# A change to a kernel

A Trainium2 kernel in raw Bass. Each change is traced through the code before it is run; then its result is given, and at the end why.

## The inputs

From the reference program:

~~~python
kernel_name = 'mk_recurrent_d1_jaxref_r8_9c4b99'
~~~

The reference program's inputs, by name, type and shape:

~~~text
L0_attn_u: float32 [2, 1024, 512]
L0_attn_Lambda_ri: float32 [64, 2]
L0_attn_p_ri: float32 [64, 2]
L0_attn_q_ri: float32 [64, 2]
L0_attn_Vc_ri: float32 [64, 64, 2]
L0_attn_Ct_ri: float32 [1, 64, 2]
L0_attn_Bp: float32 [64, 1]
L0_attn_D: float32 [1]
L0_attn_log_step: float32 [1]
L0_ffn_w1: float32 [1376, 512]
L0_ffn_w3: float32 [1376, 512]
L0_ffn_w2: float32 [512, 1376]
L0_ffn_lora_A1: float32 [16, 512]
L0_ffn_lora_B1: float32 [1376, 16]
L0_ffn_lora_A3: float32 [16, 512]
L0_ffn_lora_B3: float32 [1376, 16]
L0_ffn_lora_A2: float32 [16, 1376]
L0_ffn_lora_B2: float32 [512, 16]
~~~

## The kernel

This version passes the check below. Parts that the changes do not touch are left out, as marked.

~~~python
from contextlib import ExitStack
import numpy as np
import concourse.bass as bass
from concourse import mybir
ALU = mybir.AluOpType
ACT = mybir.ActivationFunctionType
F32 = mybir.dt.float32
F32R = mybir.dt.float32r
P = 128
D = 512
HID = 1376
R = 16
LORA_SCALE = 2.0
ROWS = 2048
NS = 64
BLK = 512
NBLK = ROWS // BLK
RT = BLK // P
DC = D // P
HT = (HID + P - 1) // P
EPS = 1e-5
COS, MASK, SIGN, MINUS_HALF, EULER, MINUS_ONE, EPSILON, EYE = 0, 4, 6, 7, 9, 10, 14, 16
MINUS_LOG_STEP, TWO_OVER_STEP, MINUS_RE, MINUS_IM = 0, 1, 2, 3
def hs(j):
    return min(P, HID - j * P)
PAIRED_FROM = 3
def group(t):
    if t < PAIRED_FROM:
        return t, hs(t)
    t0 = t - (t - PAIRED_FROM) % 2
    return t0, hs(t0) + hs(t0 + 1)
def group_end(t):
    return t if t < PAIRED_FROM else group(t)[0] + 1
def part_chunks(t):
    if t < PAIRED_FROM:
        return range(DC)
    h = t - group(t)[0]
    return range(h * DC // 2, (h + 1) * DC // 2)
def part_cols(t):
    return len(part_chunks(t)) * group(t)[1]
LINE = 256
def tile_units(t0):
    return -(-group(t0)[1] * 4 // LINE) * LINE // 4
def w13_starts():
    at, top = {}, 0
    for t0 in sorted({group(t)[0] for t in range(HT)}):
        for kind in (1, 3):
            at[kind, t0] = top
            top += 2 * DC * tile_units(t0) * 4
    return at, top
W13_AT, W13_BYTES = w13_starts()
PART_AT = [sum(part_cols(u) for u in range(t)) for t in range(HT)]
ST_COLS = 2 * D + HID
MV_COLS = 2 * HID + D
LORA_COLS = ST_COLS + MV_COLS
A_COL = {1: 0, 3: D, 2: 2 * D}
B_COL = {1: ST_COLS, 3: ST_COLS + HID, 2: ST_COLS + 2 * HID}
FIRST_COLS = {1: 2 * D, 3: 2 * D + 2 * P, 2: 2 * D + 5 * P}
LORA_FIRST = 3 * D + 5 * P
LANES_ST, LANES_MV = ST_COLS * R // P, MV_COLS * R // P
STACK = ((1, 0), (0, 1), (0, 0))
STACK_STEP = P // R
PLAIN = {1: 1, 3: 1, 2: 0}
A_FIRST = {1: 0, 3: D, 2: 2 * D + 4 * P}
FOLD_FIRST = [(1, 0), (3, 0), (1, 1), (3, 1), (2, 0)]
def folds(place, j):
    if j == 0 or j == HT - 1:
        return []
    if j == 1:
        return {"gate": [(1, 2)], "up": [(3, 2), (1, 3)], "down": [(2, 1), (3, 3)]}[place]
    if place == "down":
        return [(2, j)] if j < HT - 2 else [(2, HT - 2), (2, HT - 1)]
    return [(1 if place == "gate" else 3, j + 2)] if j < HT - 2 else []
FOLDS = FOLD_FIRST + [f for j in range(HT) for p in ("gate", "up", "down") for f in folds(p, j)]
FOLD_NO = {f: n for n, f in enumerate(FOLDS)}
POOL_LO = [(3, 1), (1, 3), (3, 3), (3, 4)]
DVE_LO = [f for f in FOLDS if f not in POOL_LO]
NORM_AT_FIRST = {(HT - 1, "up"): (0,), (HT - 1, "down"): (1,), "out": (2, 3)}
SPLIT_AT_FIRST = {(HT - 1, "down"): (0,), "out": (1, 2, 3)}
NORM_AT = {(5, "down"): (0,), (6, "down"): (1,), (7, "down"): (2,), (8, "down"): (3,), "out": ()}
SPLIT_AT = {(6, "down"): (0,), (7, "down"): (1,), (8, "down"): (2,), (9, "down"): (3,), "out": ()}
MOMENTS_AT_FIRST = {(4, "down"): (0,), (5, "down"): (1,), (6, "down"): (2, 3)}
MOMENTS_AT = {(r, "down"): (r,) for r in range(RT)}
RECIPROCAL_AT = [(2, "down"), (3, "down")]
KAPPA_AT, KROW_AT = (5, "gate"), (6, "down")
TOEPLITZ_AT = (8, "up")
# ... lines 87 to 96 left out
def spare_table():
    table, count = {}, [0, 0]
    for n, use in enumerate(spare_uses()):
        table[use] = (n % 2, count[n % 2])
        count[n % 2] += 1
    for c in (0, 1):
        table["conv", 0, c] = (c, count[c])
    return table
SPARE = spare_table()
def spare(b, use, first):
    if first:
        return SPARE[use]
    bank, n = SPARE["conv", 0, use[2]]
    return bank, n + b
def s4_constants():
    L = D
# ... lines 113 to 115 left out
    half = np.pi * l / L
# ... lines 117 to 121 left out
    powers = np.tile([-0.5, -0.5, np.e, -1.0, -1.0, -1.0, -1.0, EPS, EPS], (P, 1))
# ... lines 123 to 129 left out
def build(nc, x, xT, w1, w3, w2, lora, lora_st, lora_mv, s4_lanes, s4_vc, s4_bp, s4_scalars, trig, lanes, dft, outT):
    ctx = ExitStack()
    with ctx:
        base = (nc.sbuf_base + 63) // 64 * 64
        def at(name, shape, off, dt=F32):
            return nc.alloc_sbuf_tensor_at(name, shape, dt, offset=base + off)
        top = [0]
        def put(name, shape, dt=F32, line=32):
            off = (top[0] + line - 1) // line * line
            top[0] = off + int(np.prod(shape[1:])) * 4
            return at(name, shape, off, dt)
# ... lines 141 to 149 left out
        xn_off = top[0]
        xn = put("xn", [P, RT, D])
        g = put("g", [P, BLK])
        tz = put("tz", [P, D])
        lane_c = put("lane_c", [P, EYE + P])
        lane_d = put("lane_d", [P, 8])
        stats = put("stats", [P, 2, 6])
        moments = put("moments", [P, 4, 2])
        scales = put("scales", [P, 2, RT])
        bp_sb = put("bp_sb", [NS, 1])
        scal = put("scal", [P, 2])
        small = put("small", [P, 4])
        bvec = put("bvec", [P, 2])
        vmat = put("vmat", [P, 8])
        vtmp = put("vtmp", [P, 16])
        kap = put("kap", [P, 4, 8])
        cplx = put("cplx", [P, 12, 4])
        coef = put("coef", [P, 4])
        assert base + top[0] <= nc.sbuf_usable_end
        xnt = at("normal_rows", [P, 2, 2, DC, BLK], xt_off)
        raw = at("raw", [P, 6, BLK], xt_off + 2 * DC * BLK * 4)
        lr = at("lora_first", [R, LORA_FIRST], W13_AT[1, 7])
        spread = at("lora_spread", [P, LANES_ST + LANES_MV], W13_AT[3, 3])
        spread_hl = at("lora_spread_split", [P, 2, LANES_ST + LANES_MV], W13_AT[1, 5], F32R)
        s4_tile = 5
        top[0] = w2f_off + s4_tile * 2 * D * 4
        trig_sb = put("trig_sb", [P, 2, D])
        den_re = put("den_re", [P, D])
# ... lines 178 to 193 left out
        k_dram = nc.dram_tensor("k_scratch", [P, P + D], F32, kind="Internal")
        scales_dram = nc.dram_tensor("scales_scratch", [2, BLK], F32, kind="Internal")
        def bank(name):
            return ctx.enter_context(nc.psum_tensor(name, [P, BLK], F32))
        h1, h3 = bank("h1"), bank("h3")
# ... lines 199 to 201 left out
        OUT_ORDER = (3, 2, 1, 0)
        def sem(name):
            return ctx.enter_context(nc.semaphore(name))
        x_in = [sem(f"x_in{i}") for i in range(RT)]
        rows_in = [sem(f"rows_in{i}") for i in range(2)]
        raw_in = [sem(f"raw_in{i}") for i in range(6)]
        lora_in, const_in = sem("lora_in"), sem("const_in")
        spread_in, stack_in, stack_cleared = sem("spread_in"), sem("stack_in"), sem("stack_cleared")
        s4_in, bvec_in, dft_in = sem("s4_in"), sem("bvec_in"), sem("dft_in")
        res0_in, res_in = sem("res0_in"), sem("res_in")
        scale_rows_in, tz_in = sem("scale_rows_in"), sem("tz_in")
        out_done, scales_stored, k_stored = sem("out_done"), sem("scales_stored"), sem("k_stored")
        stats_done, stats_seen, moments_ready = sem("stats_done"), sem("stats_seen"), sem("moments_ready")
        eps_added, rstd_ready, shift_step, shift_ready = map(sem, ("eps_added", "rstd_ready", "shift_step", "shift_ready"))
        xn_ready, xt_turned = sem("xn_ready"), sem("xt_turned")
        scaled, normed = sem("scaled"), sem("normed")
        xhi_done, xlo_done = sem("xhi_done"), sem("xlo_done")
        fold_ready, fold_added, whi_done = sem("fold_ready"), sem("fold_added"), sem("whi_done")
        wlo_done, wlo_pool = sem("wlo_done"), sem("wlo_pool")
        spread_hi, spread_lo = sem("spread_hi"), sem("spread_lo")
        spare_free = [sem("spare_free0"), sem("spare_free1")]
        h1_ready, h3_ready, silu_done, g_done = map(sem, ("h1_ready", "h3_ready", "silu_done", "g_done"))
        ghi_done, glo_done, g_used = map(sem, ("ghi_done", "glo_done", "g_used"))
        g_cleared, table_loaded = sem("g_cleared"), sem("table_loaded")
        conv_ready, f_ready, gate_done, conv_used, res_done = map(
            sem, ("conv_ready", "f_ready", "gate_done", "conv_used", "res_done"))
        small_ready, den_ready, mag_ready, inv_ready, res_ready = map(
            sem, ("small_ready", "den_ready", "mag_ready", "inv_ready", "res_ready"))
# ... lines 230 to 235 left out
        def w13_tile(kind, j, hl):
            t0 = group(j)[0]
            n = DC * tile_units(t0)
            s = W13_AT[kind, t0] // 4 + hl * n
            u = (j - t0) * P
            return w13[:, s:s + n].rearrange("p (c u) -> p c u", c=DC)[:, :, u:u + P]
        def folded(kind, j, hl):
            if kind == 2:
                return w2f[0:hs(j), j, hl, :]
            t0, units = group(j)
            n = DC * tile_units(t0)
            s = W13_AT[kind, t0] // 4 + hl * n
            chunks = part_chunks(j)
            return w13[:, s:s + n].rearrange("p (c u) -> p c u", c=DC)[:, chunks[0]:chunks[-1] + 1, 0:units]
        def raw_slot(kind, j):
            return (kind - 1) * 2 + j % 2
        def raw_tile(kind, j):
            s = raw_slot(kind, j)
            if kind == 2:
                return raw[0:hs(j), s, :]
            return raw[:, s, 0:part_cols(j)].rearrange("p (c u) -> p c u", u=group(j)[1])
        def fold_cols(kind, j):
            return D if kind == 2 else part_cols(j)
        def wait_split(eng, kind, j):
            if (kind, j) in POOL_LO:
                eng.wait_ge(wlo_pool, POOL_LO.index((kind, j)) + 1)
            else:
                eng.wait_ge(wlo_done, DVE_LO.index((kind, j)) + 1)
        def resid(par, c):
            return xres[:, bass.ds(par * half_res + c * BLK, BLK)]
        def row_tile(b, r):
            if isinstance(b, int) and b < 2:
                return (xn, rows_1)[b][:, r, :]
            return rows_next[:, r % 2, :]
        def wait_residual(eng, b):
            if isinstance(b, int) and b == 0:
                eng.wait_ge(res0_in, 16)
            else:
                eng.wait_ge(res_in, 16 * b)
        def wait_group(eng, kind, j):
            for t in range(group(j)[0], group_end(j) + 1):
                wait_split(eng, kind, t)
        block = ctx.enter_context(nc.Block())
        @block.sync
        def _(sync):
            def load_rows(b, pair):
                src = x[bass.ds(b * BLK, BLK), :].rearrange("(p r) d -> p r d", r=RT)[:, 2 * pair:2 * pair + 2, :]
                if isinstance(b, int) and b < 2:
                    dst = rows_1[:, 2 * pair:2 * pair + 2, :]
                else:
                    sync.wait_ge(stats_done, b * RT + 2 * pair)
                    dst = rows_next[:, :, :]
                sync.dma_start(dst, src).then_inc(rows_in[pair], 16)
            def spread_scales(b):
                sync.wait_ge(shift_ready, (b + 1) * (RT // 2))
                sync.dma_start(scales_dram[:, :].rearrange("k (p r) -> p k r", r=RT), scales[:, :, :]) \
                    .then_inc(scales_stored, 16)
                sync.wait_ge(scales_stored, 16 * b)
                row = bass.AP(tensor=scales_dram, offset=0, ap=[[0, P], [BLK, 2], [1, BLK]])
                sync.dma_start(scale_rows[:, :, :], row).then_inc(scale_rows_in, 16)
            def load_raw(kind, j):
                if j >= 2:
                    wait_split(sync, kind, j - 2)
                if kind == 2:
                    src = w2[j * P:j * P + hs(j), :]
                else:
                    src = (w1 if kind == 1 else w3)[:, PART_AT[j]:PART_AT[j] + part_cols(j)]
                s = raw_slot(kind, j)
                dst = raw[0:hs(j), s, :] if kind == 2 else raw[:, s, 0:part_cols(j)]
                sync.dma_start(dst, src).then_inc(raw_in[s], 16)
            def load_residual(b, par):
                dst = xres[:, bass.ds(par * half_res, DC * BLK)].rearrange("p (c r) -> p c r", c=DC)
                src = xT[:, :, bass.ds(b * BLK, BLK)]
                sync.dma_start(dst, src).then_inc(res0_in if isinstance(b, int) and b == 0 else res_in, 16)
            def store(b, par):
                for n, c in enumerate(OUT_ORDER):
                    sync.wait_ge(res_done, b * DC + n + 1)
                    sync.dma_start(outT[c * P:(c + 1) * P, bass.ds(b * BLK, BLK)], resid(par, c)).then_inc(out_done, 16)
            def load_tile(r):
                sync.dma_start(xn[:, r, :], x[r * P:(r + 1) * P, :]).then_inc(x_in[r], 16)
            load_tile(0)
            sync.dma_start(lr[:, :], lora).then_inc(lora_in, 16)
            load_tile(1)
            sync.dma_start(lane_c[:, :], lanes).then_inc(const_in, 16)
            load_raw(1, 0)
            load_tile(2)
            load_tile(3)
            load_raw(3, 0)
            sync.dma_start(spread[:, 0:LANES_ST], lora_st).then_inc(spread_in, 16)
            sync.dma_start(spread[:, LANES_ST:LANES_ST + LANES_MV], lora_mv).then_inc(spread_in, 16)
            for kind, j in FOLD_FIRST[2:]:
                load_raw(kind, j)
            sync.dma_start(lane_d[:, :], s4_lanes).then_inc(s4_in, 16)
            sync.dma_start(scal[:, :], s4_scalars.to_broadcast([P, 2])).then_inc(s4_in, 16)
# ... lines 330 to 334 left out
            sync.wait_ge(spread_lo, 1)
            sync.wait_ge(stack_cleared, 2)
            for n, (st, mv) in enumerate(STACK):
                for hl, cols, lane_cols in ((st, slice(0, ST_COLS), slice(0, LANES_ST)),
                                            (mv, slice(ST_COLS, LORA_COLS), slice(LANES_ST, LANES_ST + LANES_MV))):
                    sync.dma_start(lst[n:P:STACK_STEP, cols].bitcast(F32).rearrange("r (k c) -> r k c", k=P // R),
                                   spread_hl[:, hl, lane_cols].bitcast(F32)).then_inc(stack_in, 16)
            early = [(1, 2), (3, 2), (1, 3), (3, 3)]
            for kind, j in early:
# ... lines 344 to 349 left out
            load_rows(1, 1)
            sync.wait_ge(xt_turned, RT)
            load_residual(1, 1)
            for kind, j in later[6:]:
# ... lines 354 to 368 left out
        def _(act):
            def fold_hi(kind, j):
                act.wait_ge(fold_added, FOLD_NO[kind, j] + 1)
                if (kind, j) == (1, rows_tile):
                    act.wait_ge(stats_done, 2 * RT)
                nc.scalar.copy(folded(kind, j, 0), raw_tile(kind, j)).then_inc(whi_done, 1)
            def rows_hi(r):
                act.wait_ge(xt_turned, r + 1)
                nc.scalar.copy(xt[:, 0, 0, :, r * P:(r + 1) * P],
                               f[r][:, :].rearrange("p (c u) -> p c u", c=DC)).then_inc(xhi_done, 1)
            def next_hi(b, c, par):
                act.wait_ge(normed, (b - 1) * DC + c + 1)
                nc.scalar.copy(xt[:, par, 0, c, :], xnt[:, par, 1, c, :]).then_inc(xhi_done, 1)
            def hidden(b, j):
                t = b * HT + j
                act.wait_ge(h1_ready, t + 1)
                if not (isinstance(b, int) and t == 0):
                    act.wait_ge(glo_done, t)
                nc.scalar.activation(g[:, :], h1[:, :], ACT.Silu).then_inc(silu_done, 1)
            def hidden_hi(b, j):
                t = b * HT + j
                act.wait_ge(g_done, t + 1)
                if j > 0:
                    act.wait_ge(g_used, b * (HT - 1) + j)
                elif not isinstance(b, int) or b > 0:
                    act.wait_ge(f_ready, b * DC)
                nc.scalar.copy(ghl[:, 0, :], g[:, :]).then_inc(ghi_done, 1)
            def rows_norm(r):
                act.wait_ge(shift_ready, r // 2 + 1)
                nc.scalar.activation(xn[:, r, :], xn[:, r, :], ACT.Identity, bias=scales[:, 1, r:r + 1],
                                     scale=scales[:, 0, r:r + 1]).then_inc(xn_ready, 1)
            def out_gate(b):
                for n, c in enumerate(OUT_ORDER):
                    e = b * DC + n
                    act.wait_ge(f_ready, e + 1)
                    if n >= 2 or not isinstance(b, int) or b > 0:
                        act.wait_ge(res_done, e - 1)
                    nc.scalar.activation(gate[:, n % 2, :], f[c][:, :], ACT.Silu).then_inc(gate_done, 1)
            def body(b, par_next, first, last):
                norm_at = NORM_AT_FIRST if first else NORM_AT
                for j in range(HT):
                    for place in ("gate", "up", "down"):
                        if place == "gate" and not (first and j == 0):
                            hidden(b, j)
                        if first:
                            for kind, t in folds(place, j):
                                fold_hi(kind, t)
                        if place == "up":
                            hidden_hi(b, j)
                        for c in () if last else norm_at.get((j, place), ()):
                            next_hi(b + 1, c, par_next)
                        if first and (j, place) == (1, "gate"):
                            act.wait_ge(s4_in, 16 * 3)
                            act.wait_ge(small_ready, 1)
                            for out, trig_row, n in ((den_re, 1, MINUS_RE), (den_im, 1, MINUS_IM), (res, 0, TWO_OVER_STEP)):
                                nc.scalar.activation(out[:, :], trig_sb[:, trig_row, :], ACT.Identity,
                                                     scale=small[:, n:n + 1]).then_inc(den_ready, 1)
                        if first and (j, place) == KAPPA_AT:
                            act.wait_ge(kappa_ready, 1)
                            nc.scalar.copy(kap[:, :, :], sp[SPARE[("kappa",)][0]][:, 0:32].rearrange("p (c k) -> p c k", c=4)) \
                                .then_inc(kappa_copied, 1)
                            act.wait_ge(kappa_copied, 1)
                            act.sem_inc(spare_free[SPARE[("kappa",)][0]], 1)
                        if first and (j, place) == KROW_AT:
                            act.wait_ge(krow_ready, 1)
                            nc.scalar.copy(even_odd[:, :, :],
                                           sp[SPARE[("krow",)][0]][:, :].rearrange("p (a t) -> p a t", a=2)) \
                                .then_inc(krow_copied, 1)
                            act.wait_ge(krow_copied, 1)
                            act.sem_inc(spare_free[SPARE[("krow",)][0]], 1)
                        if first and (j, place) == TOEPLITZ_AT:
                            act.wait_ge(tz_in, 16)
                            nc.scalar.copy(tzs[:, 0, :], tz[:, :]).then_inc(tz_hi, 1)
                for c in () if last else norm_at["out"]:
                    next_hi(b + 1, c, par_next)
                out_gate(b)
            act.wait_ge(g_cleared, 1)
            nc.scalar.activation(g[:, P:P + 1], g[:, 0:1], ACT.Silu).then_inc(table_loaded, 1)
            nc.scalar.copy(lst[:, ST_COLS:LORA_COLS], g[:, 0:1].to_broadcast([P, MV_COLS])).then_inc(stack_cleared, 1)
            rows_norm(0)
            rows_norm(1)
            fold_hi(1, 0)
            rows_hi(0)
            rows_hi(1)
            rows_norm(2)
            rows_norm(3)
            fold_hi(3, 0)
            rows_hi(2)
            rows_hi(3)
            act.wait_ge(spread_in, 32)
            nc.scalar.copy(spread_hl[:, 0, :], spread[:, :]).then_inc(spread_hi, 1)
            fold_hi(1, 1)
            hidden(0, 0)
            fold_hi(3, 1)
            fold_hi(2, 0)
            act.wait_ge(b_ready, 1)
            nc.scalar.copy(bvec[:, :], sp[SPARE[("B",)][0]][:, 0:2]).then_inc(b_copied, 1)
            act.wait_ge(b_copied, 1)
            act.sem_inc(spare_free[SPARE[("B",)][0]], 1)
            body(0, 1, True, False)
            with act.Fori(1, NBLK - 1) as b:
                body(b, (b + 1) % 2, False, False)
            body(NBLK - 1, None, False, True)
        @block.vector
        def _(dve):
            def fold_add(kind, j):
                n = FOLD_NO[kind, j]
                bk = SPARE["fold", (kind, j)][0]
                dve.wait_ge(raw_in[raw_slot(kind, j)], 16 * (j // 2 + 1))
                dve.wait_ge(fold_ready, n + 1)
                rt = raw_tile(kind, j)
                low = sp[bk][0:rt.shape[0], 0:fold_cols(kind, j)]
                if kind != 2:
                    low = low.rearrange("p (c u) -> p c u", u=group(j)[1])
                nc.vector.scalar_tensor_tensor(out=rt, in0=low,
                                               scalar=LORA_SCALE, in1=rt, op0=ALU.mult, op1=ALU.add) \
                    .then_inc(fold_added, 1)
                dve.wait_ge(fold_added, n + 1)
                dve.sem_inc(spare_free[bk], 1)
            def fold_lo(kind, j):
                if (kind, j) in POOL_LO:
                    return
                dve.wait_ge(whi_done, FOLD_NO[kind, j] + 1)
                nc.vector.tensor_tensor(folded(kind, j, 1), raw_tile(kind, j), folded(kind, j, 0).bitcast(F32),
                                        ALU.subtract).then_inc(wlo_done, 1)
            def rows_moments(b, r):
                i = b * RT + r
                if isinstance(b, int) and b == 0:
                    dve.wait_ge(x_in[r], 16)
                else:
                    dve.wait_ge(rows_in[r // 2], 16 * b)
                nc.vector.bn_stats(stats[:, r % 2, :], row_tile(b, r)).then_inc(stats_done, 1)
                dve.wait_ge(stats_done, i + 1)
                dve.sem_inc(stats_seen, 1)
                nc.vector.bn_aggr(moments[:, r, :], stats[:, r % 2, :]).then_inc(moments_ready, 1)
            def rows_lo(r):
                dve.wait_ge(xhi_done, r + 1)
                nc.vector.tensor_tensor(xt[:, 0, 1, :, r * P:(r + 1) * P],
                                        f[r][:, :].rearrange("p (c u) -> p c u", c=DC),
                                        xt[:, 0, 0, :, r * P:(r + 1) * P].bitcast(F32),
                                        ALU.subtract).then_inc(xlo_done, 1)
            def next_shift(b, c, par):
                dve.wait_ge(scaled, (b - 1) * DC + c + 1)
                part = xnt[:, par, 1, c, :]
                nc.vector.tensor_tensor(part, part, scale_rows[:, 1, :], ALU.add).then_inc(normed, 1)
            def next_lo(b, c, par):
                dve.wait_ge(xhi_done, b * DC + c + 1)
                nc.vector.tensor_tensor(xt[:, par, 1, c, :], xnt[:, par, 1, c, :],
                                        xt[:, par, 0, c, :].bitcast(F32), ALU.subtract).then_inc(xlo_done, 1)
            def hidden_mul(b, j):
                t = b * HT + j
                dve.wait_ge(silu_done, t + 1)
                dve.wait_ge(h3_ready, t + 1)
                nc.vector.tensor_tensor(g[:, :], g[:, :], h3[:, :], ALU.mult).then_inc(g_done, 1)
            def hidden_lo(b, j):
                t = b * HT + j
                dve.wait_ge(ghi_done, t + 1)
                nc.vector.tensor_tensor(ghl[:, 1, :], g[:, :], ghl[:, 0, :].bitcast(F32),
                                        ALU.subtract).then_inc(glo_done, 1)
            def out_sum(b, par):
                for n, c in enumerate(OUT_ORDER):
                    e = b * DC + n
                    dve.wait_ge(gate_done, e + 1)
                    dve.wait_ge(conv_ready, e + 1)
                    nc.vector.tensor_tensor(gate[:, n % 2, :], gate[:, n % 2, :], conv[c][:, :], ALU.mult) \
                        .then_inc(conv_used, 1)
                    dve.wait_ge(conv_used, e + 1)
                    if c < 2:
                        dve.sem_inc(spare_free[c], 1)
                    wait_residual(dve, b)
                    nc.vector.tensor_tensor(resid(par, c), resid(par, c), gate[:, n % 2, :], ALU.add) \
                        .then_inc(res_done, 1)
            def body(b, par, par_next, first, last):
                norm_at = NORM_AT_FIRST if first else NORM_AT
                split_at = SPLIT_AT_FIRST if first else SPLIT_AT
                moments_at = MOMENTS_AT_FIRST if first else MOMENTS_AT
                late = []
                for j in range(HT):
                    for place in ("gate", "up", "down"):
                        if place == "up" and not (first and j == 0):
                            hidden_mul(b, j)
                        if first:
                            now = folds(place, j)
                            for f_ in late:
                                fold_lo(*f_)
                            for f_ in now:
                                fold_add(*f_)
                            for f_ in now[:-1]:
                                fold_lo(*f_)
                            late = now[-1:]
                        if place == "up":
                            hidden_lo(b, j)
                        if first and (j, place) in RECIPROCAL_AT:
                            n = RECIPROCAL_AT.index((j, place))
                            dve.wait_ge(mag_ready, 1)
                            part = mag[:, n * D // len(RECIPROCAL_AT):(n + 1) * D // len(RECIPROCAL_AT)]
                            nc.vector.reciprocal(part, part).then_inc(inv_ready, 1)
                        for c in () if last else norm_at.get((j, place), ()):
                            next_shift(b + 1, c, par_next)
                        for c in () if last else split_at.get((j, place), ()):
                            next_lo(b + 1, c, par_next)
                        for r in () if last else moments_at.get((j, place), ()):
                            rows_moments(b + 1, r)
                if not last:
                    for c in norm_at["out"]:
                        next_shift(b + 1, c, par_next)
                    for c in split_at["out"]:
                        next_lo(b + 1, c, par_next)
                out_sum(b, par)
            nc.vector.memset(g[:, 0:P], 0.0).then_inc(g_cleared, 1)
            rows_moments(0, 0)
            rows_moments(0, 1)
            rows_moments(0, 2)
            fold_add(1, 0)
            rows_moments(0, 3)
            fold_lo(1, 0)
            rows_lo(0)
            rows_lo(1)
            fold_add(3, 0)
            fold_lo(3, 0)
            rows_lo(2)
            rows_lo(3)
            fold_add(1, 1)
            fold_lo(1, 1)
            fold_add(3, 1)
            fold_lo(3, 1)
            hidden_mul(0, 0)
            fold_add(2, 0)
            fold_lo(2, 0)
            body(0, 0, 1, True, False)
            with dve.Fori(1, NBLK - 1) as b:
                body(b, b % 2, (b + 1) % 2, False, False)
            body(NBLK - 1, (NBLK - 1) % 2, None, False, True)
        @block.tensor
        def _(pe):
            def take(b, use, first):
                bk, n = spare(b, use, first)
                if not isinstance(n, int) or n > 0:
                    pe.wait_ge(spare_free[bk], n)
                return sp[bk]
            def fold(kind, j):
                bankt = take(0, ("fold", (kind, j)), True)
                plain = j <= PLAIN[kind]
                a, bc = (A_FIRST[kind], FIRST_COLS[kind]) if plain else (A_COL[kind], B_COL[kind])
                fac = lr if plain else lst
                if (kind, j) == (1, PLAIN[1] + 1):
                    pe.wait_ge(stack_in, 2 * len(STACK) * 16)
                if kind == 2:
                    mm = pe.matmul(bankt[0:hs(j), :], fac[:, a + j * P:a + j * P + hs(j)], fac[:, bc:bc + D],
                                   start=True, stop=True)
                else:
                    t0, units = group(j)
                    for n, c in enumerate(part_chunks(j)):
                        mm = pe.matmul(bankt[:, n * units:(n + 1) * units], fac[:, a + c * P:a + (c + 1) * P],
                                       fac[:, bc + t0 * P:bc + t0 * P + units], start=True, stop=True)
                mm.then_inc(fold_ready, 1)
            def turn_rows(r):
                pe.wait_ge(xn_ready, r + 1)
                for c in range(DC):
                    mm = pe.transpose(f[r][:, c * P:(c + 1) * P], xn[:, r, c * P:(c + 1) * P], lane_c[:, EYE:EYE + P])
                mm.then_inc(xt_turned, 1)
            def three(out, w, m, start, stop):
                pe.matmul(out, w[1], m[0], start=start, stop=False)
                pe.matmul(out, w[0], m[1], start=False, stop=False)
                return pe.matmul(out, w[0], m[0], start=False, stop=stop)
            def hidden(b, par, j, kind, out, rows=slice(0, BLK)):
                for c in range(DC):
                    if j == 0 and kind == 1 and not (isinstance(b, int) and b == 0):
                        pe.wait_ge(xlo_done, b * DC + c + 1)
                    mm = three(out[:, rows], [w13_tile(kind, j, hl)[:, c, :] for hl in (0, 1)],
                               [xt[:, par, hl, c, rows] for hl in (0, 1)], c == 0, c == DC - 1)
                return mm
            def keep_busy(n):
                for _ in range(n):
                    pe.matmul(h1[:, 0:P], g[:, 0:P], g[:, 0:P], start=True, stop=True)
            def start():
                lo, hi = slice(0, BLK // 2), slice(BLK // 2, BLK)
                pe.wait_ge(g_cleared, 1)
                keep_busy(7)
                pe.wait_ge(lora_in, 16)
                fold(1, 0)
                fold(3, 0)
                keep_busy(1)
                pe.wait_ge(const_in, 16)
                turn_rows(0)
                turn_rows(1)
                keep_busy(2)
                pe.wait_ge(whi_done, 1)
                pe.wait_ge(xhi_done, RT // 2)
                for c in range(DC):
                    pe.matmul(h1[:, lo], w13_tile(1, 0, 0)[:, c, :], xt[:, 0, 0, c, lo], start=(c == 0), stop=False)
                wait_split(pe, 1, 0)
                pe.wait_ge(xlo_done, RT // 2)
                for c in range(DC):
                    pe.matmul(h1[:, lo], w13_tile(1, 0, 1)[:, c, :], xt[:, 0, 0, c, lo], start=False, stop=False)
                    pe.matmul(h1[:, lo], w13_tile(1, 0, 0)[:, c, :], xt[:, 0, 1, c, lo], start=False, stop=(c == DC - 1))
                turn_rows(2)
                turn_rows(3)
                wait_split(pe, 3, 0)
                hidden(0, 0, 0, 3, h3, lo)
                fold(1, 1)
                pe.wait_ge(xlo_done, RT)
                hidden(0, 0, 0, 1, h1, hi).then_inc(h1_ready, 1)
                fold(3, 1)
                hidden(0, 0, 0, 3, h3, hi).then_inc(h3_ready, 1)
                fold(2, 0)
                bankt = take(0, ("B",), True)
                pe.wait_ge(bvec_in, 32)
                for ri in range(2):
                    mm = pe.matmul(bankt[:, ri:ri + 1], vc_sb[:, ri * P:(ri + 1) * P], bp_sb[:, :], start=True, stop=True)
                mm.then_inc(b_ready, 1)
            def down_wait(b, j):
                t = b * HT + j
                pe.wait_ge(ghi_done, t + 1)
                pe.wait_ge(glo_done, t + 1)
                if j == 0 and (not isinstance(b, int) or b > 0):
                    pe.wait_ge(gate_done, b * DC)
            def down_chunk(j, c):
                return three(f[c][:, :], [w2f[:, j, hl, c * P:(c + 1) * P] for hl in (0, 1)],
                             [ghl[:, hl, :] for hl in (0, 1)], j == 0, j == HT - 1)
            def down(b, j):
                down_wait(b, j)
                for c in range(DC):
                    mm = down_chunk(j, c)
                mm.then_inc(g_used, 1)
# ... lines 694 to 725 left out
            def body(b, par, first):
                if first:
                    start()
                for j in range(1 if first else 0, HT):
                    t = b * HT + j
                    if first:
                        wait_group(pe, 1, j)
                    if j > 0:
                        pe.wait_ge(silu_done, t)
                    else:
                        pe.wait_ge(conv_used, (b - 1) * DC + 1)
                    if first and j == HT - 1:
                        pe.wait_ge(pads_cleared, 3)
                    hidden(b, par, j, 1, h1).then_inc(h1_ready, 1)
                    if first:
                        extras(j, "gate")
                    if first:
                        wait_group(pe, 3, j)
                    if j > 0:
                        pe.wait_ge(g_done, t)
                    else:
                        pe.wait_ge(conv_used, (b - 1) * DC + 2)
                    hidden(b, par, j, 3, h3).then_inc(h3_ready, 1)
                    if first:
                        extras(j, "up")
                    if j > 0:
                        if first:
                            wait_split(pe, 2, j - 1)
                        down(b, j - 1)
                    if first:
                        extras(j, "down")
                if first:
                    pe.wait_ge(tz_lo, 1)
                    wait_split(pe, 2, HT - 1)
                for n, c in enumerate(OUT_ORDER):
                    if n < DC - 1:
                        convolve(b, par, c, first)
                    if n == 0:
                        down_wait(b, HT - 1)
                    down_chunk(HT - 1, c).then_inc(f_ready, 1)
                    if n == DC - 1:
                        convolve(b, par, c, first)
# ... lines 768 to 771 left out
        def _(pool):
            steps = [0]
            def then(ins):
                steps[0] += 1
                ins.then_inc(s4_step, 1)
                pool.wait_ge(s4_step, steps[0])
            def ts(out, a, scalar, op):
                return nc.gpsimd.tensor_scalar(out, a, scalar, None, op)
            def tt(out, a, c, op):
                return nc.gpsimd.tensor_tensor(out, a, c, op)
            def rows_rstd(b, r):
                two, n = slice(r, r + 2), b * (RT // 2) + r // 2 + 1
                pool.wait_ge(moments_ready, b * RT + r + 2)
                tt(scales[:, 0, two], moments[:, two, 1], lane_c[:, EPSILON:EPSILON + 2], ALU.add).then_inc(eps_added, 1)
                pool.wait_ge(eps_added, n)
                tt(scales[:, 0, two], scales[:, 0, two], lane_c[:, MINUS_HALF:MINUS_HALF + 2], ALU.pow) \
                    .then_inc(rstd_ready, 1)
                pool.wait_ge(rstd_ready, n)
                tt(scales[:, 1, two], moments[:, two, 0], scales[:, 0, two], ALU.mult).then_inc(shift_step, 1)
                pool.wait_ge(shift_step, n)
                tt(scales[:, 1, two], scales[:, 1, two], lane_c[:, MINUS_ONE:MINUS_ONE + 2], ALU.mult) \
                    .then_inc(shift_ready, 1)
            def next_scale(b, par):
                pool.wait_ge(scale_rows_in, 16 * b)
                pool.wait_ge(res_in, 16 * b)
                for c in range(DC):
                    tt(xnt[:, par, 1, c, :], resid(par, c), scale_rows[:, 0, :], ALU.mult).then_inc(scaled, 1)
            nc.gpsimd.memset(lst[:, 0:ST_COLS].bitcast(F32), 0.0).then_inc(stack_cleared, 1)
            pool.wait_ge(const_in, 16)
            for r in range(0, RT, 2):
                rows_rstd(0, r)
            def fold_lo(kind, j):
                pool.wait_ge(whi_done, FOLD_NO[kind, j] + 1)
                tt(folded(kind, j, 1), raw_tile(kind, j), folded(kind, j, 0).bitcast(F32), ALU.subtract) \
                    .then_inc(wlo_pool, 1)
                pool.wait_ge(wlo_pool, POOL_LO.index((kind, j)) + 1)
            pool.wait_ge(spread_hi, 1)
            tt(spread_hl[:, 1, :], spread[:, :], spread_hl[:, 0, :].bitcast(F32), ALU.subtract).then_inc(spread_lo, 1)
            pool.wait_ge(spread_lo, 1)
            fold_lo(3, 1)
            pool.wait_ge(s4_in, 16 * 3)
            then(ts(small[:, MINUS_LOG_STEP:MINUS_LOG_STEP + 1], scal[:, 1:2], -1.0, ALU.mult))
            then(tt(small[:, TWO_OVER_STEP:TWO_OVER_STEP + 1], lane_c[:, EULER:EULER + 1],
                    small[:, MINUS_LOG_STEP:MINUS_LOG_STEP + 1], ALU.pow))
            then(ts(small[:, TWO_OVER_STEP:TWO_OVER_STEP + 1], small[:, TWO_OVER_STEP:TWO_OVER_STEP + 1], 2.0, ALU.mult))
            then(ts(small[:, MINUS_RE:MINUS_IM + 1], lane_d[:, 0:2], -1.0, ALU.mult))
            pool.sem_inc(small_ready, 1)
            pool.wait_ge(den_ready, 3)
            then(tt(den_im[:, :], den_im[:, :], res[:, :], ALU.add))
            then(tt(mag[:, :], den_re[:, :], den_re[:, :], ALU.mult))
            then(tt(res[:, :], den_im[:, :], den_im[:, :], ALU.mult))
            tt(mag[:, :], mag[:, :], res[:, :], ALU.add).then_inc(mag_ready, 1)
            for kind, j in POOL_LO[1:]:
                fold_lo(kind, j)
            then(ts(vtmp[:, 0:1], lane_d[:, 3:4], lane_c[:, SIGN:SIGN + 1], ALU.mult))
            then(ts(vtmp[:, 1:2], lane_d[:, 5:6], lane_c[:, SIGN:SIGN + 1], ALU.mult))
            pool.wait_ge(b_copied, 1)
            v = vmat[:, :].rearrange("p (k r) -> p k r", r=2)
            for ui, (ua, ub) in enumerate([(lane_d[:, 4:5], vtmp[:, 1:2]), (lane_d[:, 2:3], vtmp[:, 0:1])]):
# ... lines 831 to 849 left out
            def cmul(re, im, a, c, t0, t1):
                then(tt(t0, a[0], c[0], ALU.mult))
                then(tt(t1, a[1], c[1], ALU.mult))
                then(tt(re, t0, t1, ALU.subtract))
                then(tt(t0, a[0], c[1], ALU.mult))
                then(tt(t1, a[1], c[0], ALU.mult))
                then(tt(im, t0, t1, ALU.add))
# ... lines 857 to 875 left out
            tt(coef[:, 0:2], q[8][:, 0:2], q[0][:, 0:2], ALU.subtract).then_inc(coef_ready, 1)
            tt(coef[:, 2:4], q[1][:, 0:2], q[9][:, 2:4], ALU.add).then_inc(coef_ready, 1)
            then(nc.gpsimd.memset(krow[:, 0:P], 0.0))
            pool.wait_ge(krow_copied, 1)
            then(tt(krow[:, P:P + D // 2], even_odd[:, 0, :], even_odd[:, 1, :], ALU.add))
            then(tt(krow[:, P + D - 1:P + D // 2 - 1:-1], even_odd[:, 0, :], even_odd[:, 1, :], ALU.subtract))
            tt(krow[:, P:P + 1], krow[:, P:P + 1], scal[:, 0:1], ALU.add).then_inc(krow_done, 1)
            pool.wait_ge(krow_done, 1)
            pool.dma_start(k_dram[:, :], krow[:, :]).then_inc(k_stored, 16)
            pool.wait_ge(k_stored, 16)
            shifted = bass.AP(tensor=k_dram, offset=P, ap=[[P + D - 1, P], [1, D]])
            pool.dma_start(tz[:, :], shifted).then_inc(tz_in, 16)
            pool.wait_ge(xn_ready, RT)
            rows_rstd(1, 0)
            pool.wait_ge(tz_hi, 1)
# ... lines 891 to 893 left out
            for kind in (1, 3):
                s, n = W13_AT[kind, t0] // 4, 2 * DC * tile_units(t0)
                pad = w13[:, s:s + n].rearrange("p (q u) -> p q u", q=2 * DC)[:, :, units:2 * P]
                nc.gpsimd.memset(pad.bitcast(F32), 0.0).then_inc(pads_cleared, 1)
                pool.wait_ge(pads_cleared, kind // 2 + 1)
            nc.gpsimd.memset(w2f[hs(HT - 1):P, HT - 1, :, :].bitcast(F32), 0.0).then_inc(pads_cleared, 1)
            pool.wait_ge(pads_cleared, 3)
            pool.wait_ge(wlo_done, len(DVE_LO))
# ... lines 902 to 907 left out
def kernel(L0_attn_u, L0_attn_Lambda_ri, L0_attn_p_ri, L0_attn_q_ri, L0_attn_Vc_ri, L0_attn_Ct_ri, L0_attn_Bp,
# ... lines 909 to 915 left out
    def turned_tiles(w):
        wt = _np.asarray(w).T.reshape(DC, P, HID)
        parts = [wt[part_chunks(t)[0]:part_chunks(t)[-1] + 1, :, group(t)[0] * P:group(t)[0] * P + group(t)[1]]
                 for t in range(HT)]
        return _np.concatenate([p_.transpose(1, 0, 2).reshape(P, -1) for p_ in parts], axis=1)
# ... lines 921 to 946 left out
    args = [nc.dram_tensor(f"{k}_dram", a.shape, _mybir.dt.from_np(a.dtype), kind="ExternalInput").ap()
            for k, a in arrays.items()]
    args.append(nc.dram_tensor("outT_dram", (D, ROWS), F32, kind="ExternalOutput").ap())
# ... lines 950 to 953 left out
~~~

## The check

Each version is built for the chip and then run in the instruction-level simulator with its race detector on. The run must end, and the outputs must be finite and agree with the reference within bounds. A version can fail by a data race, a semaphore race, a deadlock, NaN or inf, wrong values, a read of memory that it has not written, or a refusal by the build. The simulator fills memory that was never written with NaN and refuses most reads of bytes that still belong to an earlier tile.

## Change 1, to the kernel above

~~~diff
--- before.py
+++ after.py
@@ -73,7 +73,7 @@
     return [(1 if place == "gate" else 3, j + 2)] if j < HT - 2 else []
 FOLDS = FOLD_FIRST + [f for j in range(HT) for p in ("gate", "up", "down") for f in folds(p, j)]
 FOLD_NO = {f: n for n, f in enumerate(FOLDS)}
-POOL_LO = [(3, 1), (1, 3), (3, 3), (3, 4)]
+POOL_LO = [(3, 0), (3, 1), (1, 3), (3, 3), (3, 4)]
 DVE_LO = [f for f in FOLDS if f not in POOL_LO]
 NORM_AT_FIRST = {(HT - 1, "up"): (0,), (HT - 1, "down"): (1,), "out": (2, 3)}
 SPLIT_AT_FIRST = {(HT - 1, "down"): (0,), "out": (1, 2, 3)}
@@ -159,6 +159,7 @@
         bp_sb = put("bp_sb", [NS, 1])
         scal = put("scal", [P, 2])
         small = put("small", [P, 4])
+        half = put("half", [P, 1])
         bvec = put("bvec", [P, 2])
         vmat = put("vmat", [P, 8])
         vtmp = put("vtmp", [P, 16])
@@ -168,7 +169,7 @@
         assert base + top[0] <= nc.sbuf_usable_end
         xnt = at("normal_rows", [P, 2, 2, DC, BLK], xt_off)
         raw = at("raw", [P, 6, BLK], xt_off + 2 * DC * BLK * 4)
-        lr = at("lora_first", [R, LORA_FIRST], W13_AT[1, 7])
+        lr = at("lora_first", [P, LORA_FIRST], W13_AT[1, 7])
         spread = at("lora_spread", [P, LANES_ST + LANES_MV], W13_AT[3, 3])
         spread_hl = at("lora_spread_split", [P, 2, LANES_ST + LANES_MV], W13_AT[1, 5], F32R)
         s4_tile = 5
@@ -213,6 +214,8 @@
         out_done, scales_stored, k_stored = sem("out_done"), sem("scales_stored"), sem("k_stored")
         stats_done, stats_seen, moments_ready = sem("stats_done"), sem("stats_seen"), sem("moments_ready")
         eps_added, rstd_ready, shift_step, shift_ready = map(sem, ("eps_added", "rstd_ready", "shift_step", "shift_ready"))
+        first_eps, first_rstd, first_shift = sem("first_eps"), sem("first_rstd"), sem("first_shift")
+        half_set, factors_dve, factors_pool = sem("half_set"), sem("factors_dve"), sem("factors_pool")
         xn_ready, xt_turned = sem("xn_ready"), sem("xt_turned")
         scaled, normed = sem("scaled"), sem("normed")
         xhi_done, xlo_done = sem("xhi_done"), sem("xlo_done")
@@ -287,7 +290,7 @@
                     dst = rows_next[:, :, :]
                 sync.dma_start(dst, src).then_inc(rows_in[pair], 16)
             def spread_scales(b):
-                sync.wait_ge(shift_ready, (b + 1) * (RT // 2))
+                sync.wait_ge(shift_ready, b * (RT // 2))
                 sync.dma_start(scales_dram[:, :].rearrange("k (p r) -> p k r", r=RT), scales[:, :, :]) \
                     .then_inc(scales_stored, 16)
                 sync.wait_ge(scales_stored, 16 * b)
@@ -314,11 +317,11 @@
             def load_tile(r):
                 sync.dma_start(xn[:, r, :], x[r * P:(r + 1) * P, :]).then_inc(x_in[r], 16)
             load_tile(0)
-            sync.dma_start(lr[:, :], lora).then_inc(lora_in, 16)
-            load_tile(1)
+            load_raw(1, 0)
             sync.dma_start(lane_c[:, :], lanes).then_inc(const_in, 16)
-            load_raw(1, 0)
-            load_tile(2)
+            sync.wait_ge(factors_dve, 1)
+            sync.wait_ge(factors_pool, 1)
+            sync.dma_start(lr[0:R, :], lora).then_inc(lora_in, 16)
             load_tile(3)
             load_raw(3, 0)
             sync.dma_start(spread[:, 0:LANES_ST], lora_st).then_inc(spread_in, 16)
@@ -394,7 +397,7 @@
                     act.wait_ge(f_ready, b * DC)
                 nc.scalar.copy(ghl[:, 0, :], g[:, :]).then_inc(ghi_done, 1)
             def rows_norm(r):
-                act.wait_ge(shift_ready, r // 2 + 1)
+                act.wait_ge(first_shift, r + 1)
                 nc.scalar.activation(xn[:, r, :], xn[:, r, :], ACT.Identity, bias=scales[:, 1, r:r + 1],
                                      scale=scales[:, 0, r:r + 1]).then_inc(xn_ready, 1)
             def out_gate(b):
@@ -442,29 +445,31 @@
                 for c in () if last else norm_at["out"]:
                     next_hi(b + 1, c, par_next)
                 out_gate(b)
+            for r in (1, 2):
+                act.dma_start(xn[:, r, :], x[r * P:(r + 1) * P, :]).then_inc(x_in[r], 16)
             act.wait_ge(g_cleared, 1)
             nc.scalar.activation(g[:, P:P + 1], g[:, 0:1], ACT.Silu).then_inc(table_loaded, 1)
             nc.scalar.copy(lst[:, ST_COLS:LORA_COLS], g[:, 0:1].to_broadcast([P, MV_COLS])).then_inc(stack_cleared, 1)
             rows_norm(0)
             rows_norm(1)
+            rows_hi(0)
             fold_hi(1, 0)
-            rows_hi(0)
             rows_hi(1)
+            act.wait_ge(spread_in, 32)
+            nc.scalar.copy(spread_hl[:, 0, :], spread[:, :]).then_inc(spread_hi, 1)
+            fold_hi(3, 0)
             rows_norm(2)
+            fold_hi(1, 1)
             rows_norm(3)
-            fold_hi(3, 0)
+            fold_hi(3, 1)
             rows_hi(2)
             rows_hi(3)
-            act.wait_ge(spread_in, 32)
-            nc.scalar.copy(spread_hl[:, 0, :], spread[:, :]).then_inc(spread_hi, 1)
-            fold_hi(1, 1)
-            hidden(0, 0)
-            fold_hi(3, 1)
             fold_hi(2, 0)
             act.wait_ge(b_ready, 1)
             nc.scalar.copy(bvec[:, :], sp[SPARE[("B",)][0]][:, 0:2]).then_inc(b_copied, 1)
             act.wait_ge(b_copied, 1)
             act.sem_inc(spare_free[SPARE[("B",)][0]], 1)
+            hidden(0, 0)
             body(0, 1, True, False)
             with act.Fori(1, NBLK - 1) as b:
                 body(b, (b + 1) % 2, False, False)
@@ -501,6 +506,10 @@
                 dve.wait_ge(stats_done, i + 1)
                 dve.sem_inc(stats_seen, 1)
                 nc.vector.bn_aggr(moments[:, r, :], stats[:, r % 2, :]).then_inc(moments_ready, 1)
+            def rows_first(r):
+                rows_moments(0, r)
+                dve.wait_ge(moments_ready, r + 1)
+                nc.vector.tensor_scalar(scales[:, 0, r:r + 1], moments[:, r, 1:2], EPS, None, ALU.add).then_inc(first_eps, 1)
             def rows_lo(r):
                 dve.wait_ge(xhi_done, r + 1)
                 nc.vector.tensor_tensor(xt[:, 0, 1, :, r * P:(r + 1) * P],
@@ -576,25 +585,24 @@
                         next_lo(b + 1, c, par_next)
                 out_sum(b, par)
             nc.vector.memset(g[:, 0:P], 0.0).then_inc(g_cleared, 1)
-            rows_moments(0, 0)
-            rows_moments(0, 1)
-            rows_moments(0, 2)
+            nc.vector.memset(lr[:, 0:LORA_FIRST // 2], 0.0).then_inc(factors_dve, 1)
+            rows_first(0)
+            rows_first(1)
+            rows_first(2)
             fold_add(1, 0)
-            rows_moments(0, 3)
+            rows_first(3)
+            fold_add(3, 0)
+            rows_lo(0)
             fold_lo(1, 0)
-            rows_lo(0)
             rows_lo(1)
-            fold_add(3, 0)
-            fold_lo(3, 0)
+            fold_add(1, 1)
+            fold_add(3, 1)
+            fold_lo(1, 1)
+            fold_add(2, 0)
             rows_lo(2)
             rows_lo(3)
-            fold_add(1, 1)
-            fold_lo(1, 1)
-            fold_add(3, 1)
-            fold_lo(3, 1)
+            fold_lo(2, 0)
             hidden_mul(0, 0)
-            fold_add(2, 0)
-            fold_lo(2, 0)
             body(0, 0, 1, True, False)
             with dve.Fori(1, NBLK - 1) as b:
                 body(b, b % 2, (b + 1) % 2, False, False)
@@ -644,39 +652,37 @@
             def start():
                 lo, hi = slice(0, BLK // 2), slice(BLK // 2, BLK)
                 pe.wait_ge(g_cleared, 1)
-                keep_busy(7)
+                keep_busy(11)
                 pe.wait_ge(lora_in, 16)
                 fold(1, 0)
-                fold(3, 0)
-                keep_busy(1)
                 pe.wait_ge(const_in, 16)
                 turn_rows(0)
+                fold(3, 0)
                 turn_rows(1)
-                keep_busy(2)
+                fold(1, 1)
+                fold(3, 1)
                 pe.wait_ge(whi_done, 1)
                 pe.wait_ge(xhi_done, RT // 2)
                 for c in range(DC):
                     pe.matmul(h1[:, lo], w13_tile(1, 0, 0)[:, c, :], xt[:, 0, 0, c, lo], start=(c == 0), stop=False)
+                fold(2, 0)
+                turn_rows(2)
                 wait_split(pe, 1, 0)
                 pe.wait_ge(xlo_done, RT // 2)
                 for c in range(DC):
                     pe.matmul(h1[:, lo], w13_tile(1, 0, 1)[:, c, :], xt[:, 0, 0, c, lo], start=False, stop=False)
                     pe.matmul(h1[:, lo], w13_tile(1, 0, 0)[:, c, :], xt[:, 0, 1, c, lo], start=False, stop=(c == DC - 1))
-                turn_rows(2)
                 turn_rows(3)
-                wait_split(pe, 3, 0)
-                hidden(0, 0, 0, 3, h3, lo)
-                fold(1, 1)
-                pe.wait_ge(xlo_done, RT)
-                hidden(0, 0, 0, 1, h1, hi).then_inc(h1_ready, 1)
-                fold(3, 1)
-                hidden(0, 0, 0, 3, h3, hi).then_inc(h3_ready, 1)
-                fold(2, 0)
                 bankt = take(0, ("B",), True)
                 pe.wait_ge(bvec_in, 32)
                 for ri in range(2):
                     mm = pe.matmul(bankt[:, ri:ri + 1], vc_sb[:, ri * P:(ri + 1) * P], bp_sb[:, :], start=True, stop=True)
                 mm.then_inc(b_ready, 1)
+                wait_split(pe, 3, 0)
+                hidden(0, 0, 0, 3, h3, lo)
+                pe.wait_ge(xlo_done, RT)
+                hidden(0, 0, 0, 1, h1, hi).then_inc(h1_ready, 1)
+                hidden(0, 0, 0, 3, h3, hi).then_inc(h3_ready, 1)
             def down_wait(b, j):
                 t = b * HT + j
                 pe.wait_ge(ghi_done, t + 1)
@@ -780,7 +786,7 @@
             def tt(out, a, c, op):
                 return nc.gpsimd.tensor_tensor(out, a, c, op)
             def rows_rstd(b, r):
-                two, n = slice(r, r + 2), b * (RT // 2) + r // 2 + 1
+                two, n = slice(r, r + 2), (b - 1) * (RT // 2) + r // 2 + 1
                 pool.wait_ge(moments_ready, b * RT + r + 2)
                 tt(scales[:, 0, two], moments[:, two, 1], lane_c[:, EPSILON:EPSILON + 2], ALU.add).then_inc(eps_added, 1)
                 pool.wait_ge(eps_added, n)
@@ -796,10 +802,19 @@
                 pool.wait_ge(res_in, 16 * b)
                 for c in range(DC):
                     tt(xnt[:, par, 1, c, :], resid(par, c), scale_rows[:, 0, :], ALU.mult).then_inc(scaled, 1)
+            nc.gpsimd.memset(lr[:, LORA_FIRST // 2:LORA_FIRST], 0.0).then_inc(factors_pool, 1)
+            pool.wait_ge(factors_pool, 1)
             nc.gpsimd.memset(lst[:, 0:ST_COLS].bitcast(F32), 0.0).then_inc(stack_cleared, 1)
+            pool.wait_ge(stack_cleared, 1)
+            nc.gpsimd.memset(half[:, :], -0.5).then_inc(half_set, 1)
+            pool.wait_ge(half_set, 1)
+            for r in range(RT):
+                pool.wait_ge(first_eps, r + 1)
+                tt(scales[:, 0, r:r + 1], scales[:, 0, r:r + 1], half[:, :], ALU.pow).then_inc(first_rstd, 1)
+                pool.wait_ge(first_rstd, r + 1)
+                nc.gpsimd.tensor_scalar(scales[:, 1, r:r + 1], moments[:, r, 0:1], scales[:, 0, r:r + 1], -1.0,
+                                        ALU.mult, ALU.mult).then_inc(first_shift, 1)
             pool.wait_ge(const_in, 16)
-            for r in range(0, RT, 2):
-                rows_rstd(0, r)
             def fold_lo(kind, j):
                 pool.wait_ge(whi_done, FOLD_NO[kind, j] + 1)
                 tt(folded(kind, j, 1), raw_tile(kind, j), folded(kind, j, 0).bitcast(F32), ALU.subtract) \
@@ -808,6 +823,7 @@
             pool.wait_ge(spread_hi, 1)
             tt(spread_hl[:, 1, :], spread[:, :], spread_hl[:, 0, :].bitcast(F32), ALU.subtract).then_inc(spread_lo, 1)
             pool.wait_ge(spread_lo, 1)
+            fold_lo(3, 0)
             fold_lo(3, 1)
             pool.wait_ge(s4_in, 16 * 3)
             then(ts(small[:, MINUS_LOG_STEP:MINUS_LOG_STEP + 1], scal[:, 1:2], -1.0, ALU.mult))
@@ -821,7 +837,7 @@
             then(tt(mag[:, :], den_re[:, :], den_re[:, :], ALU.mult))
             then(tt(res[:, :], den_im[:, :], den_im[:, :], ALU.mult))
             tt(mag[:, :], mag[:, :], res[:, :], ALU.add).then_inc(mag_ready, 1)
-            for kind, j in POOL_LO[1:]:
+            for kind, j in POOL_LO[2:]:
                 fold_lo(kind, j)
             then(ts(vtmp[:, 0:1], lane_d[:, 3:4], lane_c[:, SIGN:SIGN + 1], ALU.mult))
             then(ts(vtmp[:, 1:2], lane_d[:, 5:6], lane_c[:, SIGN:SIGN + 1], ALU.mult))
~~~

### Trace

1. Hunks in order.
   - `POOL_LO` gains (3, 0), so `DVE_LO` loses it.
   - `half` [P, 1] is new in SBUF.
   - `lr` grows from R to P partitions.
   - Six semaphores are new: `first_eps`, `first_rstd`, `first_shift`, `half_set`, `factors_dve`, `factors_pool`.
   - `spread_scales` waits for two fewer `shift_ready`.
   - Sync: loads are reordered, with waits on the factor clears. `lr[0:R]` is the DMA target.
   - ACT: `rows_norm` waits on `first_shift`, ACT issues x tiles 1 and 2, and the folds, rows and `hidden(0, 0)` are reordered.
   - DVE: `rows_first`, a memset of half of `lr`, and a new fold order.
   - PE: `start` is reordered, and B comes before the h3 matmuls.
   - Pool: memsets of `lr` and `half`, a per-row rstd, waits on `stack_cleared`, `fold_lo(3, 0)`, and `POOL_LO[2:]`.

2. Do the split counters agree with the new lists? `FOLD_FIRST` numbers (1,0)=0, (3,0)=1, (1,1)=2, (3,1)=3, (2,0)=4. ACT runs `fold_hi` in that order, so `whi_done` 1 to 5 mean what they say. DVE runs `fold_add` in that order. `DVE_LO` begins (1,0), (1,1), (2,0), and DVE's `fold_lo` calls follow it. Pool runs (3,0), (3,1), then `POOL_LO[2:]`, with `wlo_pool` 1, 2, 3 and on. `load_raw(3, 2)` now waits for `wlo_pool` 1 through `wait_split`, which chooses by list.

3. Do the spare banks still fit? `spare_uses` is left out, but PE takes the banks in the old sequence: (1,0), (3,0), (1,1), (3,1), (2,0), B. The table that passed therefore still describes it. Banks alternate 0,1,0,1,0,1, with counts 0,0,1,1,2,2.

4. Can the new order deadlock?
   - Sync waits for both factor clears. DVE's comes after one memset and Pool's is its first instruction, so `lora_in` comes.
   - PE does fold(1,0), then turn_rows(0), which needs `xn_ready` 1. The chain is rows_first(0), Pool pow and shift, rows_norm(0).
   - fold(1,1) needs `spare_free[0]` 1 from fold_add(1,0). fold(3,1) needs `spare_free[1]` 1 from fold_add(3,0).
   - DVE's rows_lo(0) needs `xhi_done` 1, which ACT gives after rows_norm(0) and rows_norm(1). Its rows_lo(1) needs turn_rows(1), which PE does before fold(1,1).
   - fold(2,0) needs `spare_free[0]` 2 from fold_add(1,1), which DVE does before it needs fold(2,0).
   - ACT rows_hi(2) needs turn_rows(2), after fold(2,0). turn_rows(3) needs `wlo_done` 1 and `xlo_done` 2, both already passed on DVE.
   - B needs `spare_free[1]` 2 from fold_add(3,1), and `bvec_in`, whose loads are left out.
   - ACT waits `b_ready` before hidden(0,0), and PE produces B before h1 is complete. No cycle shows in the printed lines.

5. Does the wider `lr` read unwritten or foreign bytes? LORA_FIRST is 1536 + 640 = 2176. DVE clears columns 0 to 1087, Pool 1088 to 2175, on all 128 partitions. `sync.wait_ge(factors_dve, 1)` and `sync.wait_ge(factors_pool, 1)` precede the DMA into rows 0 to 15, and PE waits `lora_in`. Rows 16 to 127 contribute zero products. The bytes are 8704, over the 8192 of tile (1,7) and 512 of (3,7). Those weights are written only after later folds, and `fold_ready` puts them behind PE's last read of `lr`.

6. Is the first-block normalization ordered and legal? `rows_first(r)` waits `moments_ready` r+1, then writes `scales[:, 0, r]`. Pool waits `first_eps`, takes the pow with `half` after `half_set`, waits `first_rstd`, and multiplies the mean by `scales[:, 0, r]` and -1.0. All operands are SBUF, [P, 1]. ACT waits `first_shift` r+1. Later, `rows_rstd(1, 0)` uses n = 1 on the now untouched `eps_added`, after `pool.wait_ge(xn_ready, RT)`, which also covers the first-block reads. `spread_scales(1)` waits for 2, the two increments block 1 gives.

7. Are the h1 and h3 groups disturbed? The lo group of h1 has `start=True` once, and between its parts PE writes only a spare bank and `f[2]`. The hi group starts after lo has ended. By the PSUM page of the Trainium skill a `first_mm` clears bits and not data, so the finished lo half keeps its sums.

8. Who can satisfy Pool's new waits? `factors_pool` and `half_set` have one increment each. `stack_cleared` is different. Pool issues `nc.gpsimd.memset(lst[:, 0:ST_COLS].bitcast(F32), 0.0).then_inc(stack_cleared, 1)` and then `pool.wait_ge(stack_cleared, 1)`. ACT also increments it: `nc.scalar.copy(lst[:, ST_COLS:LORA_COLS], ...).then_inc(stack_cleared, 1)`.

9. Is ACT's increment ordered against Pool's wait? ACT reaches its copy after `g_cleared` and the Silu that loads the table. It waits for nothing from Pool: `rows_norm(0)`, the first use of `first_shift`, comes after the copy. Pool waits for nothing from ACT before this wait. So value 1 can come from ACT while Pool's memset still runs, or from that memset. Previously the only printed wait was sync's `stack_cleared` 2, which needs both increments and is unambiguous.

10. Does a later line make the ambiguity harmless for data? The next Pool write is `half`, disjoint from `lst`, and sync's full count of 2 still guards the stack DMAs. So no wrong bytes follow. The wait itself nevertheless can be met by two unordered increments. Elsewhere the kernel keeps such producers apart, as with `wlo_done` and `wlo_pool`.

11. Remaining places. x tiles 1 and 2 come on ACT's queue with their own `x_in` semaphores, and DVE waits on each. `half` adds about 32 bytes; the SBUF total cannot be formed because lines 141 to 149 are left out. ACT's `fold_hi` and DVE's `fold_lo` still read raw tiles before the reload that `wait_split` guards.

12. Weighing: counters, banks, memory and values close. The one open fault is `pool.wait_ge(stack_cleared, 1)`, a partial count on a semaphore raised by ACT and Pool with nothing between them. It is in the start code, ahead of any output. The forecast is a semaphore race; the remaining doubt is whether the detector objects when the data behind the wait is safe.

Verdict before the run: it fails with a semaphore race (chance of passing: 17 in 100).

### Result

The version failed with a semaphore race.

~~~text
SemaphoreRace: Pool (I-2790) waits for semaphore $116 stack_cleared >= 1, which can be met by Pool (I-2788) (incremented it to 1) and also by Activation (I-319) (incremented it to 2): on hardware the wait may pass after either.
~~~

## Trying a fix

Steps 8 and 9 found this fault. Pool's I-2788 fits the `lst` memset, whose increment makes 1, and Activation's I-319 the copy, whose increment makes 2; I-2790 is `pool.wait_ge(stack_cleared, 1)`. Step 10 shows that nothing needs this wait, so it goes; sync's wait for 2 counts both.

~~~diff
--- before.py
+++ after.py
@@ -806,5 +806,4 @@
             pool.wait_ge(factors_pool, 1)
             nc.gpsimd.memset(lst[:, 0:ST_COLS].bitcast(F32), 0.0).then_inc(stack_cleared, 1)
-            pool.wait_ge(stack_cleared, 1)
             nc.gpsimd.memset(half[:, :], -0.5).then_inc(half_set, 1)
             pool.wait_ge(half_set, 1)
~~~

With the partial wait gone, the only printed wait on `stack_cleared` asks for 2, which needs both single increments. The memset of `half` shares no bytes with `lst` and keeps its own semaphore, and the passing version also had no wait behind the `lst` memset. No count or space changes. The remaining risk is a fault that the early stop hid: the wider `lr` against an overlay in a left-out line, or the `bvec_in` loads. That weighs less than the closed counts. Chance of passing: 79 in 100.

The patched version passed the check.

The run confirms that without the wait no race is reported, and the left-out `lr` overlays and `bvec_in` loads raised no fault; the patched version was not run on a chip. The patch cures the fault by removing the ambiguous wait. It gives up only Pool's pause before `half`. The forecast's "no wait behind the `lst` memset" is false: `pool.wait_ge(const_in, 16)` followed it; no wait there was for the memset. No other printed place needs mending.

## Why change 1 failed

The message reports a wait that either increment can meet. The rule behind it decides the case: for a wait for at least a count, an increment that it did not count but that can meet the wait in place of a counted one must be ordered after the wait or after the increments that it counted. ACT's is ordered after neither. Before the change, sync's wait for 2 needed both increments, so either order served.

On a chip the early pass would likely do no damage (not run): next behind the wait stands the memset of `half`, and the code has no reader of `lst` relying on it. Only the checker objects.

The trace in hindsight. The forecast was right. Steps 8 and 9 decided it. Step 10 found that no wrong bytes follow, which the printed lines bear out. The message settles the doubt in step 12: the detector objects although the data behind the wait is safe. Recounted: `LORA_FIRST` is 1536 + 640 = 2176, its halves are 1088 columns, and a row is 8704 bytes; the fold numbers 0 to 4 and the bank counts 0,0,1,1,2,2 hold. Step 3 leaned on the left-out `spare_uses`, and step 4 on the unseen `bvec_in` loads; the patched version keeps both orders and passed.

To carry over. When a wait asks for part of the increments of a semaphore that more than one producer raises, check each increment that it does not count. If that increment can meet the wait in place of a counted one, it must be ordered after the wait or after the increments that the wait counts, even where the data behind the wait is safe.
